# A change to a kernel

A Trainium2 kernel in raw Bass for eight cores. Each change is traced through the code before it is run; then its result is given, and at the end why.

## The kernel

This version passes the check below. Parts that the changes do not touch are left out, as marked.

~~~python
from contextlib import ExitStack
import concourse.bass as bass
from concourse import mybir
F32 = mybir.dt.float32
I32 = mybir.dt.int32
BF16 = mybir.dt.bfloat16
ALU = mybir.AluOpType
ACT = mybir.ActivationFunctionType
AX_X = mybir.AxisListType.X
CORES = 8
P = 128
HEADS = 16
DK = 64
DV = 128
TAPS = 4
SEQS = 2
PARTS = 2
TILES = SEQS * PARTS
SEQ = PARTS * P
TOKS = SEQS * SEQ
HALF_TOKS = SEQS * P
UNITS = 4
UH = HEADS // UNITS
# ... lines 24 to 32 left out
RSQRT_STEPS = 11
WARM_UPS = 16
RSQRT_MAGIC = float(0x5F3759DF)
LN_EPS = 1e-5
L2_EPS = 1e-6
RMS_EPS = 1e-5
Q_SCALE = DK ** -0.5
# ... lines 40 to 42 left out
ORDER = {
# ... lines 44 to 46 left out
    "tensor": """
# ... lines 48 to 50 left out
        proj.3.2>0 normsT.1>7 decay.1.1>3 kk.0.0>26 decay.1.2>7 kk.0.1>13 decay.1.3>4 kk.1.0>26 proj.3.3>7
        kk.1.1>01 qk.0.0>35 decay.2.0>4 ktok.0>2 qk.0.1>60 decay.2.1>1 norms.2>3 decay.2.2>5 gam>2 decay.2.3>6
        gate.0.0>0 vt.0.0>4 gate.0.1>7 decay.3.0>1 decay.3.1>0 vt.0.1>5 decay.3.2>4 normsT.2>6 decay.3.3>2
        kk.2.0>13 norms.3>0 kk.2.1>57 vt.0.2>6 gate.0.2>4 vt.0.3>2 normsT.3>0 vproj.1.0>1 kk.3.0>36 vproj.1.1>5
        kk.3.1>70 vproj.1.2>4 gate.0.3>2 vproj.1.3>1 qk.1.0>36 gate.1.0>5 qk.1.1>27 gate.1.1>0 ktok.1>4
        gate.1.2>5 qk.2.0>36 gate.1.3>0 qk.2.1>15 vt.1.0>2 qk.3.0>74 vt.1.1>0 Y32.0>3 vt.1.2>6 Y32.1>2 vt.1.3>1
        TY.0>5 WY.0>0 Y64.0.0>7 TY.1>4 Y64.0.1>3 W64.0.0>6 WY.1>2 y.0.0>51 W64.0.1>0 qk.3.1>74 Y64.1.0>3
        state.0>6 Y64.1.1>2 o.0.0>51 ks.0>03 W64.1.0>7 ktok.2>4 W64.1.1>6 y.0.1>25 y.1.0>10 o.0.1>37 qs.0>46
        state.1>2 turn.0.0>51 o.1.0>03 ks.1>72 Y32.2>4 attn.0.0>6 y.1.1>51 WY.2>0 TY.2>3 o.1.1>47 qs.1>26
        turn.0.1>51 Y64.2.0>0 vproj.2.0>3 Y64.2.1>4 vproj.2.1>7 attn.0.1>5 vproj.2.2>1 gate.2.0>2 vproj.2.3>6
        gate.2.1>0 turn.1.0>35 gate.2.2>2 W64.2.0>0 gate.2.3>7 attn.1.0>1 W64.2.1>3 Y32.3>5 ktok.3>2 vt.2.0>4
        vt.2.1>6 vt.2.2>7 TY.3>0 vt.2.3>1 turn.1.1>35 Y64.3.0>4 vproj.3.0>6 y.2.0>72 vproj.3.1>0 Y64.3.1>1
        vproj.3.2>3 state.2>5 vproj.3.3>4 o.2.0>72 ks.2>61 attn.1.1>0 WY.3>5 y.2.1>34 vt.3.0>7 W64.3.0>2
        vt.3.1>6 o.2.1>10 qs.2>53 y.3.0>47 W64.3.1>2 vt.3.2>6 turn.2.0>10 state.3>5 vt.3.3>3 o.3.0>47 gate.3.0>2
        ks.3>65 gate.3.1>3 gate.3.2>4 turn.2.1>72 gate.3.3>3 attn.2.0>1 y.3.1>04 attn.2.1>6 o.3.1>57 turn.3.0>23
        qs.3>10 attn.3.0>4 hT.0>6 up.0.0.0>5 logits.0>7 up.0.0.1>2 turn.3.1>31 up.0.0.2>0 up.0.1.0>4 up.0.1.1>6
        attn.3.1>5 up.0.1.2>7 down.0.0>2 up.0.2.0>3 down.0.1>10 up.0.2.1>4 up.0.2.2>6 up.0.3.0>5 hT.1>7
        up.0.3.1>2 logits.1>3 up.0.3.2>1 down.0.2>04 up.0.4.0>6 down.0.3>75 up.0.4.1>2 up.0.4.2>3 up.1.0.0>1
        up.1.0.1>0 down.0.4>47 up.1.0.2>5 up.1.1.0>6 up.1.1.1>2 down.1.0>3 up.1.1.2>1 up.1.2.0>0 up.1.2.1>4
        down.1.1>75 up.1.2.2>6 up.1.3.0>2 up.1.3.1>3 down.1.2>10 up.1.3.2>4 up.1.4.0>7 up.1.4.1>5 down.1.3>62
        up.1.4.2>3 down.1.4>10""",
    "scalar": """
        open proj.0.0 proj.0.1 ab proj.0.2 proj.0.3 vproj.0.0 proj.1.0 silu_k.0 proj.1.1 silu_q.0 proj.1.2
        vproj.0.1 proj.1.3 silu_k.1 norms.0 proj.2.0 vproj.0.2 silu_q.1 decay.0.0 proj.2.1 decay.0.1 proj.2.2
        decay.0.2 proj.2.3 norms.1 decay.0.3 proj.3.0 decay.1.0 proj.3.1 decay.1.1 proj.3.2 vproj.0.3 decay.1.2
        vsilu.0.0 decay.1.3 silu_k.2 silu_q.2 proj.3.3 vsilu.0.1 decay.2.0 silu_k.3 decay.2.1 silu_q.3 gate.0.0
        decay.2.2 vt.0.0 decay.2.3 gam decay.3.0 norms.2 decay.3.1 vt.0.1 gate.0.1 decay.3.2 decay.3.3 norms.3
        vt.0.2 gate.0.2 vproj.1.0 vt.0.3 vproj.1.1 vproj.1.2 gate.0.3 vproj.1.3 vsilu.1.0 gate.1.0 gate.1.1
        gate.1.2 vsilu.1.1 gate.1.3 vt.1.0 vt.1.1 Y32.0 vt.1.2 Y32.1 TY.0 vt.1.3 WY.0 Y64.0.0 TY.1 Y64.0.1
# ... lines 80 to 82 left out
        vsilu.2.0 vsilu.2.1 W64.2.1 Y32.3 vt.2.0 vt.2.1 vt.2.2 TY.3 vt.2.3 turn.1.1 Y64.3.0 vproj.3.0 y.2.0
        vproj.3.1 Y64.3.1 vproj.3.2 state.2 vproj.3.3 vsilu.3.0 o.2.0 squares.2.0 vsilu.3.1 WY.3 y.2.1 vt.3.0
        W64.3.0 vt.3.1 o.2.1 y.3.0 squares.2.1 W64.3.1 vt.3.2 state.3 vt.3.3 o.3.0 gate.3.0 squares.3.0 gate.3.1
        turn.2.0 gate.3.2 turn.2.1 gate.3.3 y.3.1 o.3.1 turn.3.0 squares.3.1 hT.0 up.0.0.0 logits.0 up.0.0.1
        turn.3.1 up.0.0.2 up.0.1.0 up.0.1.1 up.0.1.2 up.0.2.0 up.0.2.1 up.0.2.2 up.0.3.0 hT.1 up.0.3.1 up.0.3.2
        logits.1 up.0.4.0 up.0.4.1 up.0.4.2 up.1.0.0 up.1.0.1 up.1.0.2 up.1.1.0 up.1.1.1 up.1.1.2 up.1.2.0
        up.1.2.1 up.1.2.2 up.1.3.0 up.1.3.1 up.1.3.2 up.1.4.0 up.1.4.1 up.1.4.2""",
    "vector": """
        open ab conv.0.0 conv.0.1 log_decays.0 conv.0.2 log_decays.1 conv.0.3 log_decays.2 conv.1.0 log_decays.3
# ... lines 92 to 156 stand in the diff
    for word in ORDER[engine].split():
        name, *at = word.split(">")[0].split(".")
        out.append((name, *map(int, at)))
    return out
def banks_of():
    return [[int(b) for b in word.split(">")[1]] for word in ORDER["tensor"].split()]
def fills_of(step):
    what, *at = step
    by_parity = {"kk": 1, "qk": 1, "y": 1, "o": 1, "turn": 1, "ks": 0, "qs": 0}
# ... lines 166 to 169 left out
    if what == "down":
        return [(what, *at, e) for e in range(1 if at[1] == 0 else 2)]
    return [step]
def build_layer(nc, x, w_q, w_k, w_v, w_a, w_b, w_g, w_out, A_log, dt_bias, conv_q, conv_k, conv_v,
# ... lines 174 to 177 left out
    place, bank_of, before, held = {}, {}, {}, {}
# ... lines 179 to 186 left out
    with ExitStack() as ctx:
        def sb(name, shape, dt=F32):
            return ctx.enter_context(nc.sbuf_tensor(name, shape, dt))
        def sem(name):
            return ctx.enter_context(nc.semaphore(name))
        w_qk = sb("w_qk", [P, 2 * HEADS * DK])
        w_val = sb("w_val", [P, HEADS * DV])
        w_gate = sb("w_gate", [P, HEADS * DV])
# ... lines 195 to 214 left out
        xin = sb("xin", [P, TILES, P])
        xn = sb("xn", [P, TILES, P])
        xT = sb("xT", [P, TOKS])
        qkT = sb("qkT", [P, UNITS, 4, TOKS])
        eb = sb("eb", [P, UNITS, 4, 4, P])
        nt = sb("nt", [P, UNITS, 4, 4, P])
        vr = sb("vr", [P, 2, 4, 4, DV])
        sgate = sb("sgate", [P, 2, 4, 4, DV])
        vT = sb("vT", [P, UH, TOKS])
# ... lines 224 to 227 left out
        state = sb("state", [P, 2, 4, DV])
        ktok = [t[:, :, :].rearrange("p m (h d) -> p m h d", h=2) for t in (xn, sb("ktok", [P, 4, P]))]
        kscale = sb("kscale", [P, UNITS, SEQS, UH])
# ... lines 231 to 239 left out
        silu_of = nt[:, 0, :, :, :].rearrange("p g m t -> p (g m t)")[:, 0:4 * HALF_TOKS].rearrange("p (r t) -> p r t", r=4)
        hT = xT
        wexp = sb("wexp", [P, TILES, EXPERTS])
        sub_in = nc.dram_tensor("sub_in", (UNITS, PAIRS, SUBS, SUB, SUB), F32, kind="Internal").ap()
        sub_out = nc.dram_tensor("sub_out", (2, UNITS, PAIRS, SUBS, SUB, SUB), F32, kind="Internal").ap()
        def rows(name, n=HEADS):
            return sb(name, [P, TILES, n])[:, :, :]
        early = state[:, 0].rearrange("p m d -> p (m d)")
# ... lines 248 to 256 stand in the diff
        rt = [early[:, i * TILES * EXPERTS:(i + 1) * TILES * EXPERTS].rearrange("p (c e) -> p c e", c=TILES) for i in range(6)]
        rtmax, rtsum = sb("rtmax", [P, TILES])[:, :], sb("rtsum", [P, TILES])[:, :]
        banks = [ctx.enter_context(nc.psum_tensor(f"bank{i}", [P, TOKS], F32)) for i in range(8)]
        def bank(*key):
            return banks[bank_of[key]]
        filled = {k: sem(f"{k}_filled") for k in kinds}
        read = {k: sem(f"{k}_read") for k in kinds}
        def await_fill(eng, *key):
# ... lines 265 to 267 left out
        x_in, ab_in, small_in, con_in, qk0_in, qk_in, v0_in, gate_in, o_in, route_in = (
            sem(n) for n in ("x_in", "ab_in", "small_in", "con_in", "qk0_in", "qk_in", "v0_in", "gate_in",
                             "o_in", "route_in"))
        up_in, down_in = sem("up_in"), sem("down_in")
        decay_row_ready, x_normed, ab_args, ab_exps, g_ready = (
            sem(n) for n in ("decay_row_ready", "x_normed", "ab_args", "ab_exps", "g_ready"))
        proj_tap, vproj_tap, gm_ready, bars_ready, conv_done, vconv_done = (
            sem(n) for n in ("proj_tap", "vproj_tap", "gm_ready", "bars_ready", "conv_done", "vconv_done"))
        k_silu, q_silu, k_squares, q_squares, v_silu = (
            sem(n) for n in ("k_silu", "q_silu", "k_squares", "q_squares", "v_silu"))
        m_ready, r_ready, sub_stored, sub_loaded, inv_solved, inv_stored = (
            sem(n) for n in ("m_ready", "r_ready", "sub_stored", "sub_loaded", "inv_solved", "inv_stored"))
        blocks_in, right_in = ([sem(f"{n}{i}") for i in range(2)] for n in ("blocks_in", "right_in"))
        t_zeroed, kscaled, gamma_negated, o_squared, gated, w_o_scaled, units_set, neg_b_ready, weighed = (
            sem(n) for n in ("t_zeroed", "kscaled", "gamma_negated", "o_squared", "gated", "w_o_scaled", "units_set", "neg_b_ready", "weighed"))
# ... lines 283 to 288 stand in the diff
            return v.unsqueeze(3).broadcast_to([P, v.shape[1], v.shape[2], n])
        def by_pair(v):
            return v.rearrange("p (s k) t -> p s k t", s=SEQS)
        def flat(v):
            return v.rearrange("p m t -> p (m t)")
        def by_seq(v):
            return v.rearrange("p (s t) -> p s t", s=SEQS)
        def of_part(t, part):
            return t[:, SEQS * part:SEQS * (part + 1)]
# ... lines 298 to 304 left out
        with nc.Block() as block:
            @block.sync
            def _(sp):
# ... lines 308 to 310 left out
                cols = UH * DK
# ... lines 312 to 320 left out
                sp.dma_start(w_o[:, :, :], w_out.rearrange("(h d) n -> d h n", d=DV)).then_inc(o_in, 16)
                with nc.allow_non_contiguous_dma(reason="the router's weights are small"):
                    sp.dma_start(w_route[:, :], gate_w.rearrange("e h -> h e")).then_inc(route_in, 16)
                def sub_out_step(u):
                    await_read(sp, "kk", u, 1, 1)
# ... lines 326 to 345 left out
                def experts_in():
# ... lines 347 to 349 left out
                    await_fill(sp, "vproj", UNITS - 1, 3)
                    sp.dma_start(w_up2[:, 0:EXPERTS * INTER].rearrange("p (e i) -> p e i", e=EXPERTS), wu.rearrange("e h i -> h e i")).then_inc(up_in, 16)
                    sp.dma_start(w_up2[:, EXPERTS * INTER:], swu).then_inc(up_in, 16)
                    await_fill(sp, "gate", UNITS - 1, TILES - 1)
# ... lines 354 to 360 left out
                def store(h):
                    await_read(sp, "down", h, EXPERTS // 2, 1)
                    sp.dma_start(out.rearrange("s (c p) d -> p c s d", p=P)[:, h], xin[:, SEQS * h:SEQS * (h + 1), :]).then_inc(stored, 16)
                mine = {"experts_in": experts_in, "store": store, "sub_out": sub_out_step, "sub_in": sub_in_step, "sub_done": sub_done_step, "blocks": blocks_step}
# ... lines 365 to 369 left out
            def _(pe):
# ... lines 371 to 393 left out
                def gam():
                    claim("gam")
                    pe.wait_ge(g_ready, 1)
                    mm(bank("gam")[:, 0:SEQS * HEADS], le_mask, g_tok[:, SEQS:, :]).then_inc(filled["gam"], 1)
# ... lines 398 to 403 left out
                def decay(u, g):
# ... lines 405 to 409 left out
                    mm(bank("decay", u, g)[:, :], ident16, bars16[:, :].unsqueeze(1).broadcast_to([P, 4, P]),
                       start=False).then_inc(filled["decay"], 1)
# ... lines 412 to 417 left out
                def normsT(u):
# ... lines 419 to 422 left out
                    last.then_inc(filled["normsT"], 1)
# ... lines 424 to 433 left out
                def kk(u, part):
                    pe.wait_ge(k_silu, u + 1)
                    both_parities(("kk", u, part), u, part, lambda par, seq, k2, m: (head_T(u, k2, par, part, seq),) * 2)
                def qk(u, part):
# ... lines 438 to 445 left out
                def vt(u, g):
# ... lines 447 to 451 left out
                    last.then_inc(filled["vt"], 1)
                def gate(u, c):
                    claim("gate", u, c)
                    pe.wait_ge(gate_in, 16)
                    mm(bank("gate", u, c)[:, :], xT[:, tok_cols(c // SEQS, c % SEQS)],
                       w_gate[:, UH * DV * u:UH * DV * (u + 1)]).then_inc(filled["gate"], 1)
# ... lines 458 to 497 left out
                def ktok_(u):
# ... lines 499 to 501 left out
                    last.then_inc(filled["ktok"], 1)
                def y(u, part):
                    await_read(pe, "W64", u, part)
                    for par in range(2):
# ... lines 506 to 509 left out
                        else:
                            await_read(pe, "ks", u, par)
# ... lines 512 to 514 left out
                def state_(u):
                    claim("state", u)
                    await_read(pe, "ktok", u)
# ... lines 518 to 526 left out
                def o(u, part):
                    await_read(pe, "qk", u, part, 1)
# ... lines 529 to 543 left out
                def attn(u, part):
# ... lines 545 to 551 left out
                    last.then_inc(filled["attn"], 1)
# ... lines 553 to 561 left out
                def logits(h):
# ... lines 563 to 568 left out
                    last.then_inc(filled["logits"], 1)
                def up(h, i, j):
# ... lines 571 to 587 left out
                    last.then_inc(filled["up"], 1)
                def down(h, i):
                    pe.wait_ge(down_in, 16 * 6)
                    pe.wait_ge(down_zeroed, 1)
                    await_read(pe, "up", h, i, 2)
# ... lines 593 to 596 left out
                    for seq in range(SEQS):
# ... lines 598 to 605 left out
                        for e in range(2):
                            r = slice(HALF * e, HALF * (e + 1))
                            last = mm(bank("down", h, i, e)[:, t], z[r, 2, t], w_down[r, n, 2, :], start=False)
                            if seq == SEQS - 1:
                                last.then_inc(filled["down"], 1)
                    if i == 0:
                        last.then_inc(filled["down"], 1)
                mine = {"open": open_step, "ab": ab_, "gam": gam, "proj": proj, "decay": decay, "norms": norms, "normsT": normsT, "kk": kk, "qk": qk, "vproj": vproj,
# ... lines 614 to 620 left out
            def _(act):
# ... lines 622 to 635 left out
                def gam():
                    await_fill(act, "gam")
                    A.activation(gamma.rearrange("p s h -> p (s h)"), bank("gam")[:, 0:SEQS * HEADS], ACT.Exp).then_inc(read["gam"], 1)
# ... lines 639 to 645 left out
                def decay_exp(u, g):
                    await_fill(act, "decay", u, g)
                    A.activation(flat(eb[:, u, g]), bank("decay", u, g)[:, :], ACT.Exp).then_inc(read["decay"], 1)
# ... lines 649 to 657 left out
                def newest_taps_v(u, i):
# ... lines 659 to 661 left out
                    A.activation(vT[:, i, :], bank("vproj", u, i)[:, :], ACT.Copy,
                                 scale=taps_v[:, UH * u + i, TAPS - 1:TAPS]).then_inc(vproj_tap, 1)
# ... lines 664 to 667 left out
                def copy_v(u, g):
                    await_fill(act, "vt", u, g)
                    A.activation(flat(vr[:, u % 2, g]), bank("vt", u, g)[:, :], ACT.Copy).then_inc(read["vt"], 1)
# ... lines 671 to 714 left out
                def squares(u, part):
                    for par in range(2):
                        g = 2 * part + par
                        if part:
                            await_read(act, "qs", u, par)
# ... lines 720 to 725 left out
                    last.then_inc(o_squared, 1)
# ... lines 727 to 734 left out
                def route_exp(h):
                    await_read(act, "logits", h)
                    A.activation(of_part(rt[1], h), of_part(rt[0], h), ACT.Exp).then_inc(route_exps, 1)
                def silu_up(h, i, j):
                    m = place["up", h, i, j] - 1
                    rows_ = min(P, SHARED - P * j) if i == 0 else P
                    await_fill(act, "up", h, i, j)
                    if m >= 4:
                        act.wait_ge(read["up"], m - 3)
                    A.activation(silu_of[0:rows_, m % 4, :], bank("up", h, i, j)[0:rows_, 0:HALF_TOKS], ACT.Silu).then_inc(up_silu, 1)
                mine = {"open": open_step, "ab": ab_, "gam": gam, "proj": newest_taps_qk, "decay": decay_exp,
# ... lines 746 to 753 left out
            def _(dve):
                V = nc.vector
                steps = [0]
                def link(ins):
                    steps[0] += 1
                    ins.then_inc(dve_step, 1)
                    dve.wait_ge(dve_step, steps[0])
                chain = {}
                def chain_wait(name):
                    if name in chain:
                        dve.wait_ge(dve_step, chain[name])
                def chain_mark(name, ins):
                    steps[0] += 1
                    chain[name] = steps[0]
                    ins.then_inc(dve_step, 1)
                def rsqrt_step(y, z, tmp, k):
                    if k == 0:
                        return V.tensor_scalar(tmp.bitcast(I32), z.bitcast(I32), 1, None, ALU.logical_shift_right)
                    if k == 1:
                        return V.tensor_scalar(y.bitcast(I32), tmp.bitcast(I32), -1.0, RSQRT_MAGIC, ALU.mult, ALU.add)
                    if k % 3 == 2:
                        return V.tensor_tensor(tmp, y, y, ALU.mult)
                    if k % 3 == 0:
                        return V.scalar_tensor_tensor(out=tmp, in0=tmp, scalar=-0.5, in1=z, op0=ALU.mult, op1=ALU.mult)
                    return V.scalar_tensor_tensor(out=y, in0=tmp, scalar=1.5, in1=y, op0=ALU.add, op1=ALU.mult)
# ... lines 779 to 781 left out
                def layernorm():
# ... lines 783 to 790 left out
                    var, rstd, tmp = (ln_tmp[:, i, :] for i in range(3))
# ... lines 792 to 811 left out
                def log_decays(k):
# ... lines 813 to 815 left out
                    chain_wait("log_decays")
                    def series(n):
                        return lambda: V.scalar_tensor_tensor(out=t3, in0=t3, scalar=1.0 / n, in1=t2, op0=ALU.add, op1=ALU.mult)
                    ins = [
                        lambda: V.tensor_scalar(t1, e_a, 2.0, None, ALU.add),
# ... lines 821 to 825 left out
                        lambda: V.scalar_tensor_tensor(out=t3, in0=t3, scalar=1.0, in1=t1, op0=ALU.add, op1=ALU.mult),
                        lambda: V.tensor_scalar(lin, lin, 0.0, None, ALU.max),
                        lambda: V.scalar_tensor_tensor(out=t3, in0=t3, scalar=2.0, in1=lin, op0=ALU.mult, op1=ALU.add),
                        lambda: V.tensor_tensor(g_tok, t3, every_tile(decay_row[:, :]), ALU.mult),
                        lambda: V.tensor_scalar(t2, e_b, 1.0, None, ALU.add),
                        lambda: V.reciprocal(t2, t2),
                        lambda: V.tensor_scalar(beta_tok, t2, 2.0, None, ALU.mult)][k]()
                    if k == 15:
                        ins.then_inc(g_ready, 1)
                    else:
                        chain_mark("log_decays", ins)
                def conv(what, u, i, dst, t, tap_done):
# ... lines 838 to 840 left out
                    for d in range(2, TAPS):
                        ins = V.scalar_tensor_tensor(out=dst[:, :, d:], in0=src[:, :, 0:SEQ - d], scalar=t[:, TAPS - 1 - d:TAPS - d],
                                                     in1=dst[:, :, d:], op0=ALU.mult, op1=ALU.add)
                        if d < TAPS - 1:
                            link(ins)
                    ins.then_inc(read[what], 1)
                def conv_qk(u, i):
                    conv("proj", u, i, qkT[:, u, i, :], (taps_k if i < 2 else taps_q)[:, 2 * u + i % 2, :], proj_tap)
                def conv_v(u, i):
                    conv("vproj", u, i, vT[:, i, :], taps_v[:, UH * u + i, :], vproj_tap)
                def of_unit(t, u):
                    return t[:, :, UH * u:UH * (u + 1)]
                def norms(u):
                    await_fill(dve, "normsT", u)
                    z = z_qk[:, u]
                    V.tensor_scalar(z.rearrange("p c (i h) -> p c i h", h=2),
# ... lines 857 to 863 stand in the diff
                                           op0=ALU.mult, op1=ALU.mult).then_inc(neg_b_ready, 1)
                def kk(u, part):
                    for par in range(2):
                        g = 2 * part + par
                        await_fill(dve, "kk", u, part, par)
                        dve.wait_ge(weighed, 4 * u + g + 1)
# ... lines 870 to 887 stand in the diff
                def solve(pair, j, k):
                    rows_, cols = j + 1, SUB - 1 - j
                    n, w = sub_n[pair], sub_w[pair]
                    prod = sub_t[pair].rearrange("p a b -> p (a b)")[:, 0:rows_ * cols].rearrange("p (a b) -> p a b", a=rows_)
                    if j == 0 and k == 0:
                        dve.wait_ge(units_set, 2 * pair + 2)
                        dve.wait_ge(sub_loaded, 16 * (pair + 1))
                    chain_wait(f"solve{pair}")
                    if k == 0:
                        chain_mark(f"solve{pair}", V.tensor_tensor(prod, w[:, 0:rows_, j].unsqueeze(2).broadcast_to([P, rows_, cols]),
                                                                   n[:, j, j + 1:].unsqueeze(1).broadcast_to([P, rows_, cols]), ALU.mult))
                        return
                    ins = V.tensor_tensor(w[:, 0:rows_, j + 1:], w[:, 0:rows_, j + 1:], prod, ALU.add)
                    if j < SUB - 2:
                        chain_mark(f"solve{pair}", ins)
                    else:
                        ins.then_inc(inv_solved, 1)
                def sub_done(pair):
                    dve.wait_ge(inv_solved, 2 * pair + 1)
                    V.tensor_copy(sub_t[pair], sub_w[pair].rearrange("p a b -> p b a")).then_inc(inv_solved, 1)
                def qk(u, part):
# ... lines 909 to 914 left out
                    for par in range(2):
                        e = flat(eb[:, u, 2 * part + par])
                        await_fill(dve, "qk", u, part, par)
                        V.scalar_tensor_tensor(out=e, in0=bank("qk", u, part, par)[:, :], scalar=-1.0, in1=e, op0=ALU.mult,
                                               op1=ALU.mult).then_inc(read["qk"], 1)
                def ktok_use(u):
                    dve.wait_ge(kscaled, 2 * u + 2)
                    await_fill(dve, "ktok", u)
                    V.tensor_tensor(ktok[u % 2].rearrange("p m h d -> p (m h) d"),
                                    bank("ktok", u)[:, :].rearrange("p (n d) -> p n d", d=DK),
                                    kscale[:, u].rearrange("p s h -> p (s h)").unsqueeze(2).broadcast_to([P, 2 * UH, DK]),
                                    ALU.mult).then_inc(read["ktok"], 1)
                def from_state(what, u, t):
                    for par in range(2):
                        g = 2 + par
                        await_fill(dve, what, u, par)
                        if what == "ks":
                            dve.wait_ge(r_ready, 4 * u + g + 1)
                            dve.wait_ge(gamma_negated, 1)
                        else:
                            await_read(dve, "o", u, 1, par)
                        for m, (seq, k2) in enumerate(pairs_of):
                            h = UH * u + 2 * k2 + par
                            v = vr[:, u % 2, g, m, :]
# ... lines 939 to 965 stand in the diff
                            last = V.scalar_tensor_tensor(out=v, in0=v, scalar=o_fac[:, u, SEQS * part + seq, h:h + 1],
                                                          in1=sgate[:, u % 2, g, m, :], op0=ALU.mult, op1=ALU.mult)
                        last.then_inc(gated, 1)
                def attn(u, part):
                    await_fill(dve, "attn", u, part)
                    if u:
                        await_read(dve, "attn", u - 1, part)
                    to = flat(of_part(xin, part))
                    V.tensor_tensor(to, bank("attn", u, part)[:, 0:HALF_TOKS], to, ALU.add).then_inc(read["attn"], 1)
                def hidden_norm(h, k):
                    tiles = range(SEQS * h, SEQS * (h + 1))
                    var, rstd, tmp = (ln_tmp[:, i, SEQS * h:SEQS * (h + 1)] for i in range(3))
                    chain_wait("ln")
                    if k == 0:
                        await_read(dve, "attn", UNITS - 1, h)
                        for c in tiles:
                            ins = V.bn_stats(stats[:, c, :], xin[:, c, :])
                    elif k == 1:
                        for c in tiles:
                            ins = V.bn_aggr(mv[:, c, :], stats[:, c, :])
                    elif k == 2:
                        ins = V.tensor_scalar(var, of_part(mv, h)[:, :, 1], LN_EPS, None, ALU.add)
                    elif k < RSQRT_STEPS + 3:
                        ins = rsqrt_step(rstd, var, tmp, k - 3)
# ... lines 990 to 993 left out
                    chain_mark("ln", ins)
                def over_experts(v):
                    return v.unsqueeze(2).broadcast_to([P, SEQS, EXPERTS])
                def logits(h, k):
                    top = of_part(rtmax, h)
                    scores = bank("logits", h)[:, 0:SEQS * EXPERTS].rearrange("p (c e) -> p c e", c=SEQS)
                    if k == 0:
                        await_fill(dve, "logits", h)
                        chain_mark("route", V.tensor_reduce(out=top, in_=scores, axis=AX_X, op=ALU.max))
                    else:
                        chain_wait("route")
                        V.tensor_tensor(of_part(rt[0], h), scores, over_experts(top), ALU.subtract).then_inc(read["logits"], 1)
                def route(h, k):
# ... lines 1007 to 1011 left out
                    chain_wait("route")
# ... lines 1013 to 1019 left out
                    chain_mark("route", [
# ... lines 1021 to 1024 left out
                        both(first, first, second, ALU.add), both(first, first, p, ALU.mult), row(total, first, ALU.add),
                        lambda: V.tensor_scalar(total, total, 1e-20, None, ALU.add), lambda: V.reciprocal(total, total),
                        both(weights, first, over_experts(total), ALU.mult)][k]())
                def up(h, i, j):
                    m = place["up", h, i, j] - 1
                    rows_ = min(P, SHARED - P * j) if i == 0 else P
                    await_fill(dve, "up", h, i, j)
                    dve.wait_ge(up_silu, m + 1)
                    if i >= 2:
                        await_fill(dve, "down", h, i - 2, min(i - 2, 1))
                    V.tensor_tensor(z_of[0:rows_, h, i % 2, j, :], bank("up", h, i, j)[0:rows_, HALF_TOKS:], silu_of[0:rows_, m % 4, :],
                                    ALU.mult).then_inc(read["up"], 1)
                def down(h, i):
                    if i == 0:
                        await_fill(dve, "down", h, i, 0)
                        to = flat(of_part(xin, h))
                        V.tensor_tensor(to, bank("down", h, i, 0)[:, 0:HALF_TOKS], to, ALU.add).then_inc(read["down"], 1)
                        return
                    chain_wait("route")
                    for e in range(2):
                        await_fill(dve, "down", h, i, e)
                        dve.wait_ge(read["down"], place["down", h, i, e] - 1)
                        for seq in range(SEQS):
                            c = SEQS * h + seq
                            n = 2 * (i - 1) + e
                            last = V.scalar_tensor_tensor(out=xin[:, c, :], in0=bank("down", h, i, e)[:, P * seq:P * (seq + 1)],
                                                          scalar=wexp[:, c, n:n + 1], in1=xin[:, c, :], op0=ALU.mult, op1=ALU.add)
                        last.then_inc(read["down"], 1)
                mine = {"open": open_step, "ab": decay_args, "log_decays": log_decays, "conv": conv_qk, "vconv": conv_v, "normsT": norms, "factor": factor,
                        "kk": kk, "w_o": scale_w_o, "solve": solve, "sub_done": sub_done,
                        "qk": qk, "ktok": ktok_use, "ks": lambda u: from_state("ks", u, neg_gamma),
                        "qs": lambda u: from_state("qs", u, gamma), "sums": sums,
                        "gating": gating, "attn": attn, "hnorm": hidden_norm, "logits": logits, "route": route, "up": up, "down": down}
                for what, *at in steps_of("vector"):
                    if what in mine:
                        mine[what](*at)
            @block.gpsimd
            def _(pool):
                G = nc.gpsimd
                G.memset(y64[:, 0:P // HALF, :], 0.0).then_inc(warm_up_set, 1)
                pool.wait_ge(con_in, 16)
# ... lines 1066 to 1071 stand in the diff
                    G.memset(sub_w[pair], 0.0).then_inc(units_set, 1)
                    pool.wait_ge(units_set, 2 * pair + 1)
                    G.memset(sub_w[pair].rearrange("p a b -> p (a b)")[:, 0:area:SUB + 1], 1.0).then_inc(units_set, 1)
                def gam():
                    await_read(pool, "gam")
                    G.tensor_scalar(neg_gamma, gamma, -1.0, None, ALU.mult).then_inc(gamma_negated, 1)
                def experts_in():
                    await_fill(pool, "gate", UNITS - 1, TILES - 1)
                    pool.wait_ge(r_ready, 4 * UNITS)
                    for lo in (0, HALF):
                        last = G.memset(w_down[lo:lo + HALF - REST, 0:EXPERTS // 2, 2, :], 0.0)
                    last.then_inc(down_zeroed, 1)
                def gm_step(u, g):
                    n = place["decay", u, g]
                    if n == 1:
                        pool.wait_ge(g_ready, 1)
                    if n > 2:
                        pool.wait_ge(filled["decay"], n - 2)
                    part, par = g // 2, g % 2
                    G.tensor_tensor(by_pair(gm[:, (n - 1) % 2]), le_mask.unsqueeze(1).unsqueeze(1).broadcast_to([P, SEQS, 2, P]),
                                    over_cols(at_unit(g_tok, u, part, par), P), ALU.mult).then_inc(gm_ready, 1)
                def add_tap(dst, buffer, done):
                    dst, src = by_seq(dst), by_seq(buffer)
                    G.tensor_tensor(dst[:, :, 1:], dst[:, :, 1:], src[:, :, 0:SEQ - 1], ALU.add).then_inc(done, 1)
                def conv_add(u, i):
                    await_read(pool, "proj", u, i)
                    add_tap(qkT[:, u, i, :], squares_of(u)[:, i, :], conv_done)
                def vconv_add(u, i):
                    await_read(pool, "vproj", u, i)
                    add_tap(vT[:, i, :], flat(vr[:, u % 2, i]), vconv_done)
                def weigh(u, g):
                    pool.wait_ge(neg_b_ready, u + 1)
                    await_read(pool, "decay", u, g)
                    e = by_pair(eb[:, u, g])
                    G.tensor_tensor(e, e, over_cols(at_unit(neg_b, u, g // 2, g % 2), P), ALU.mult).then_inc(weighed, 1)
                def lengthen(u, g):
                    part, par = g // 2, g % 2
                    await_read(pool, "vt", u, g)
# ... lines 1110 to 1116 stand in the diff
def layout_constants():
    import numpy as np
    i = np.arange(P)[:, None]
    j = np.arange(P)[None, :]
    parts = [i == j, i <= j, i > j, i // HALF == np.arange(SUB)[None, :]]
    return np.ascontiguousarray(np.concatenate(parts, axis=1).astype(np.float32))
_INS = ["L0_attn_x", "L0_attn_w_q", "L0_attn_w_k", "L0_attn_w_v", "L0_attn_w_a", "L0_attn_w_b", "L0_attn_w_g",
        "L0_attn_w_out", "L0_attn_A_log", "L0_attn_dt_bias", "L0_attn_conv_q", "L0_attn_conv_k", "L0_attn_conv_v",
# ... lines 1125 to 1148 left out
~~~

## The check

Each version is built for the chip and then run in the instruction-level simulator with its race detector on. The run must end, and the outputs must be finite and agree with the reference within bounds. A version can fail by a data race, a semaphore race, a deadlock, NaN or inf, wrong values, a read of memory that it has not written, or a refusal by the build. The simulator fills memory that was never written with NaN and refuses most reads of bytes that still belong to an earlier tile.

## Change 1, to the kernel above

~~~diff
--- before.py
+++ after.py
@@ -92,65 +92,52 @@
         vconv.0.0 log_decays.4 w_o log_decays.5 conv.1.1 log_decays.6 log_decays.7 log_decays.8 log_decays.9
         log_decays.10 log_decays.11 log_decays.12 conv.1.2 log_decays.13 vconv.0.1 log_decays.14 conv.1.3
         log_decays.15 log_decays.16 log_decays.17 log_decays.18 conv.2.0 normsT.0 vconv.0.2 conv.2.1 conv.2.2
-        conv.2.3 normsT.1 conv.3.0 factor.0.0 conv.3.1 kk.0.0 conv.3.2 kk.0.1 vconv.0.3 kk.1.0 factor.0.1
-        factor.0.2 factor.0.3 kk.1.1 factor.0.4 qk.0.0 factor.0.5 ktok.0 factor.0.6 factor.0.7 factor.0.8 qk.0.1
-        conv.3.3 factor.0.9 factor.0.10 factor.0.11 factor.0.12 solve.0.0.0 sums.0.0.0 solve.0.0.1 solve.0.1.0
-        solve.0.1.1 solve.0.2.0 solve.0.2.1 solve.0.3.0 solve.0.3.1 solve.0.4.0 solve.0.4.1 solve.0.5.0
-        solve.0.5.1 solve.0.6.0 solve.0.6.1 solve.0.7.0 solve.0.7.1 solve.0.8.0 solve.0.8.1 solve.0.9.0
-        solve.0.9.1 solve.0.10.0 solve.0.10.1 solve.0.11.0 solve.0.11.1 solve.0.12.0 solve.0.12.1 solve.0.13.0
-        solve.0.13.1 solve.0.14.0 solve.0.14.1 solve.0.15.0 solve.0.15.1 solve.0.16.0 solve.0.16.1 solve.0.17.0
-        solve.0.17.1 solve.0.18.0 solve.0.18.1 solve.0.19.0 normsT.2 solve.0.19.1 solve.0.20.0 solve.0.20.1
-        solve.0.21.0 solve.0.21.1 solve.0.22.0 solve.0.22.1 kk.2.0 solve.0.23.0 solve.0.23.1 kk.2.1 solve.0.24.0
-        solve.0.24.1 solve.0.25.0 normsT.3 solve.0.25.1 factor.1.0 solve.0.26.0 factor.1.1 solve.0.26.1
-        factor.1.2 solve.0.27.0 factor.1.3 solve.0.27.1 vconv.1.0 solve.0.28.0 kk.3.0 solve.0.28.1 factor.1.4
-        solve.0.29.0 vconv.1.1 solve.0.29.1 factor.1.5 solve.0.30.0 kk.3.1 solve.0.30.1 vconv.1.2 sub_done.0
-        qk.1.0 vconv.1.3 qk.1.1 ktok.1 qk.2.0 solve.1.0.0 factor.1.6 solve.1.0.1 factor.1.7 solve.1.1.0
-        factor.1.8 solve.1.1.1 qk.2.1 solve.1.2.0 factor.1.9 solve.1.2.1 factor.1.10 solve.1.3.0 qk.3.0
-        solve.1.3.1 factor.1.11 solve.1.4.0 factor.1.12 solve.1.4.1 solve.1.5.0 solve.1.5.1 solve.1.6.0
+        conv.2.3 normsT.1 conv.3.0 factor.0.0 conv.3.1 kk.0.0 conv.3.2 kk.0.1 vconv.0.3 kk.1.0 factor.0.1 factor.0.2
+        factor.0.3 kk.1.1 factor.0.4 qk.0.0 factor.0.5 ktok.0 factor.0.6 factor.0.7 factor.0.8 qk.0.1 conv.3.3
+        factor.0.9 factor.0.10 factor.0.11 solve.0.0.0 solve.0.0.1 solve.0.1.0 solve.0.1.1 solve.0.2.0 solve.0.2.1
+        solve.0.3.0 solve.0.3.1 solve.0.4.0 solve.0.4.1 solve.0.5.0 solve.0.5.1 solve.0.6.0 solve.0.6.1 solve.0.7.0
+        solve.0.7.1 solve.0.8.0 solve.0.8.1 solve.0.9.0 solve.0.9.1 solve.0.10.0 solve.0.10.1 solve.0.11.0
+        solve.0.11.1 solve.0.12.0 solve.0.12.1 solve.0.13.0 solve.0.13.1 solve.0.14.0 solve.0.14.1 solve.0.15.0
+        solve.0.15.1 solve.0.16.0 solve.0.16.1 solve.0.17.0 solve.0.17.1 solve.0.18.0 solve.0.18.1 solve.0.19.0
+        normsT.2 solve.0.19.1 solve.0.20.0 solve.0.20.1 solve.0.21.0 solve.0.21.1 solve.0.22.0 solve.0.22.1 kk.2.0
+        solve.0.23.0 solve.0.23.1 kk.2.1 solve.0.24.0 solve.0.24.1 solve.0.25.0 normsT.3 solve.0.25.1 factor.1.0
+        solve.0.26.0 factor.1.1 solve.0.26.1 factor.1.2 solve.0.27.0 factor.1.3 solve.0.27.1 vconv.1.0 solve.0.28.0
+        kk.3.0 solve.0.28.1 factor.1.4 solve.0.29.0 vconv.1.1 solve.0.29.1 factor.1.5 solve.0.30.0 kk.3.1
+        solve.0.30.1 vconv.1.2 sub_done.0 qk.1.0 vconv.1.3 qk.1.1 ktok.1 qk.2.0 solve.1.0.0 factor.1.6 solve.1.0.1
+        factor.1.7 solve.1.1.0 factor.1.8 solve.1.1.1 qk.2.1 solve.1.2.0 factor.1.9 solve.1.2.1 factor.1.10
+        solve.1.3.0 qk.3.0 solve.1.3.1 solve.1.4.0 factor.1.11 solve.1.4.1 solve.1.5.0 solve.1.5.1 solve.1.6.0
         solve.1.6.1 solve.1.7.0 solve.1.7.1 solve.1.8.0 solve.1.8.1 solve.1.9.0 solve.1.9.1 solve.1.10.0
         solve.1.10.1 solve.1.11.0 solve.1.11.1 solve.1.12.0 solve.1.12.1 solve.1.13.0 solve.1.13.1 solve.1.14.0
         solve.1.14.1 solve.1.15.0 solve.1.15.1 solve.1.16.0 solve.1.16.1 solve.1.17.0 solve.1.17.1 solve.1.18.0
         solve.1.18.1 solve.1.19.0 solve.1.19.1 solve.1.20.0 solve.1.20.1 solve.1.21.0 solve.1.21.1 solve.1.22.0
         solve.1.22.1 solve.1.23.0 qk.3.1 solve.1.23.1 solve.1.24.0 solve.1.24.1 solve.1.25.0 solve.1.25.1
         solve.1.26.0 solve.1.26.1 solve.1.27.0 solve.1.27.1 solve.1.28.0 solve.1.28.1 solve.1.29.0 ks.0 ktok.2
-        solve.1.29.1 sums.0.0.1 solve.1.30.0 sums.0.0.2 solve.1.30.1 sums.0.0.3 sub_done.1 sums.0.0.4 sums.0.0.5
-        sums.0.0.6 sums.0.0.7 sums.0.0.8 sums.0.0.9 sums.0.0.10 sums.0.0.11 sums.0.0.12 sums.0.0.13 sums.0.0.14
-        gating.0.0 sums.0.1.0 qs.0 ks.1 sums.0.1.1 sums.0.1.2 attn.0.0 sums.0.1.3 sums.0.1.4 sums.0.1.5
-        sums.0.1.6 sums.0.1.7 sums.0.1.8 sums.0.1.9 sums.0.1.10 sums.0.1.11 sums.0.1.12 sums.0.1.13 sums.0.1.14
-        sums.1.0.0 gating.0.1 sums.1.0.1 sums.1.0.2 sums.1.0.3 sums.1.0.4 sums.1.0.5 sums.1.0.6 qs.1 sums.1.0.7
-        sums.1.0.8 sums.1.0.9 sums.1.0.10 sums.1.0.11 sums.1.0.12 sums.1.0.13 vconv.2.0 sums.1.0.14 attn.0.1
-        sums.1.1.0 gating.1.0 sums.1.1.1 vconv.2.1 sums.1.1.2 vconv.2.2 sums.1.1.3 vconv.2.3 sums.1.1.4
-        sums.1.1.5 sums.1.1.6 sums.1.1.7 sums.1.1.8 sums.1.1.9 attn.1.0 sums.1.1.10 sums.1.1.11 sums.1.1.12
-        sums.1.1.13 sums.1.1.14 sums.2.0.0 gating.1.1 ktok.3 vconv.3.0 vconv.3.1 vconv.3.2 vconv.3.3 ks.2
-        attn.1.1 sums.2.0.1 sums.2.0.2 sums.2.0.3 sums.2.0.4 sums.2.0.5 sums.2.0.6 sums.2.0.7 sums.2.0.8
-        sums.2.0.9 sums.2.0.10 sums.2.0.11 sums.2.0.12 sums.2.0.13 sums.2.0.14 gating.2.0 sums.2.1.0 qs.2
-        sums.2.1.1 sums.2.1.2 sums.2.1.3 sums.2.1.4 sums.2.1.5 sums.2.1.6 sums.2.1.7 sums.2.1.8 sums.2.1.9
-        sums.2.1.10 sums.2.1.11 sums.2.1.12 sums.2.1.13 sums.2.1.14 gating.2.1 ks.3 sums.3.0.0 sums.3.0.1
-        sums.3.0.2 sums.3.0.3 sums.3.0.4 sums.3.0.5 sums.3.0.6 attn.2.0 sums.3.0.7 sums.3.0.8 sums.3.0.9
-        sums.3.0.10 sums.3.0.11 sums.3.0.12 sums.3.0.13 sums.3.0.14 sums.3.1.0 gating.3.0 attn.2.1 qs.3 attn.3.0
-        hnorm.0.0 hnorm.0.1 hnorm.0.2 hnorm.0.3 hnorm.0.4 hnorm.0.5 hnorm.0.6 hnorm.0.7 hnorm.0.8 sums.3.1.1
-        hnorm.0.9 sums.3.1.2 hnorm.0.10 sums.3.1.3 hnorm.0.11 sums.3.1.4 hnorm.0.12 sums.3.1.5 hnorm.0.13
-        sums.3.1.6 hnorm.0.14 sums.3.1.7 sums.3.1.8 sums.3.1.9 sums.3.1.10 sums.3.1.11 sums.3.1.12 sums.3.1.13
-        sums.3.1.14 gating.3.1 up.0.0.0 logits.0.0 logits.0.1 route.0.0 route.0.1 route.0.2 route.0.3 route.0.4
+        solve.1.29.1 sums.0.0 solve.1.30.0 solve.1.30.1 sub_done.1 gating.0.0 qs.0 ks.1 sums.0.1 attn.0.0 gating.0.1
+        sums.1.0 qs.1 vconv.2.0 attn.0.1 gating.1.0 sums.1.1 vconv.2.1 vconv.2.2 vconv.2.3 attn.1.0 gating.1.1
+        ktok.3 vconv.3.0 vconv.3.1 vconv.3.2 vconv.3.3 ks.2 attn.1.1 sums.2.0 gating.2.0 qs.2 sums.2.1 gating.2.1
+        ks.3 sums.3.0 attn.2.0 gating.3.0 attn.2.1 qs.3 attn.3.0 hnorm.0.0 hnorm.0.1 hnorm.0.2 hnorm.0.3 hnorm.0.4
+        hnorm.0.5 hnorm.0.6 hnorm.0.7 hnorm.0.8 sums.3.1 hnorm.0.9 hnorm.0.10 hnorm.0.11 hnorm.0.12 hnorm.0.13
+        hnorm.0.14 gating.3.1 up.0.0.0 logits.0.0 logits.0.1 route.0.0 route.0.1 route.0.2 route.0.3 route.0.4
         route.0.5 route.0.6 up.0.0.1 route.0.7 route.0.8 route.0.9 route.0.10 up.0.0.2 route.0.11 up.0.1.0
         route.0.12 up.0.1.1 route.0.13 route.0.14 attn.3.1 route.0.15 hnorm.1.0 route.0.16 hnorm.1.1 route.0.17
         hnorm.1.2 up.0.1.2 route.0.18 hnorm.1.3 route.0.19 hnorm.1.4 down.0.0 hnorm.1.5 hnorm.1.6 hnorm.1.7
         hnorm.1.8 up.0.2.0 hnorm.1.9 hnorm.1.10 hnorm.1.11 hnorm.1.12 down.0.1 hnorm.1.13 up.0.2.1 hnorm.1.14
-        up.0.2.2 up.0.3.0 logits.1.0 up.0.3.1 logits.1.1 up.0.3.2 down.0.2 route.1.0 route.1.1 route.1.2
-        route.1.3 route.1.4 route.1.5 down.0.3 up.0.4.0 route.1.6 up.0.4.1 route.1.7 route.1.8 up.0.4.2
-        route.1.9 route.1.10 up.1.0.0 route.1.11 route.1.12 route.1.13 up.1.0.1 route.1.14 route.1.15 route.1.16
-        route.1.17 down.0.4 route.1.18 up.1.0.2 route.1.19 up.1.1.0 up.1.1.1 down.1.0 up.1.1.2 up.1.2.0 up.1.2.1
-        down.1.1 up.1.2.2 up.1.3.0 up.1.3.1 down.1.2 up.1.3.2 up.1.4.0 up.1.4.1 down.1.3 up.1.4.2 down.1.4""",
+        up.0.2.2 up.0.3.0 logits.1.0 up.0.3.1 logits.1.1 up.0.3.2 down.0.2 route.1.0 route.1.1 route.1.2 route.1.3
+        route.1.4 route.1.5 down.0.3 up.0.4.0 route.1.6 up.0.4.1 route.1.7 route.1.8 up.0.4.2 route.1.9 route.1.10
+        up.1.0.0 route.1.11 route.1.12 route.1.13 up.1.0.1 route.1.14 route.1.15 route.1.16 route.1.17 down.0.4
+        route.1.18 up.1.0.2 route.1.19 up.1.1.0 up.1.1.1 down.1.0 up.1.1.2 up.1.2.0 up.1.2.1 down.1.1 up.1.2.2
+        up.1.3.0 up.1.3.1 down.1.2 up.1.3.2 up.1.4.0 up.1.4.1 down.1.3 up.1.4.2 down.1.4""",
     "gpsimd": """
         set_units.0 conv_add.0.0 conv_add.0.1 conv_add.0.2 conv_add.0.3 conv_add.1.0 vconv_add.0.0 conv_add.1.1
-        conv_add.1.2 vconv_add.0.1 conv_add.1.3 decay.0.0 decay.0.1 conv_add.2.0 decay.0.2 vconv_add.0.2
-        decay.0.3 weigh.0.0 decay.1.0 weigh.0.1 decay.1.1 weigh.0.2 decay.1.2 weigh.0.3 decay.1.3 weigh.1.0
-        conv_add.2.1 weigh.1.1 conv_add.2.2 weigh.1.2 conv_add.2.3 weigh.1.3 decay.2.0 conv_add.3.0 decay.2.1
-        vconv_add.0.3 decay.2.2 conv_add.3.1 decay.2.3 conv_add.3.2 set_units.1 decay.3.0 conv_add.3.3 decay.3.1
-        decay.3.2 vt.0.0 decay.3.3 gam vt.0.1 weigh.2.0 weigh.2.1 weigh.2.2 weigh.2.3 vt.0.2 weigh.3.0 weigh.3.1
-        vt.0.3 weigh.3.2 vconv_add.1.0 weigh.3.3 vconv_add.1.1 vconv_add.1.2 vconv_add.1.3 vt.1.0 vt.1.1 vt.1.2
-        vt.1.3 vconv_add.2.0 vconv_add.2.1 vconv_add.2.2 vconv_add.2.3 vt.2.0 vt.2.1 vt.2.2 vt.2.3 vconv_add.3.0
-        vconv_add.3.1 vconv_add.3.2 vconv_add.3.3 vt.3.0 vt.3.1 vt.3.2 vt.3.3 experts_in""",
+        conv_add.1.2 vconv_add.0.1 conv_add.1.3 decay.0.0 decay.0.1 conv_add.2.0 decay.0.2 vconv_add.0.2 decay.0.3
+        weigh.0.0 decay.1.0 weigh.0.1 decay.1.1 weigh.0.2 decay.1.2 weigh.0.3 decay.1.3 weigh.1.0 conv_add.2.1
+        weigh.1.1 conv_add.2.2 weigh.1.2 conv_add.2.3 weigh.1.3 decay.2.0 conv_add.3.0 decay.2.1 vconv_add.0.3
+        decay.2.2 conv_add.3.1 decay.2.3 conv_add.3.2 set_units.1 decay.3.0 conv_add.3.3 decay.3.1 decay.3.2 vt.0.0
+        decay.3.3 gam vt.0.1 weigh.2.0 weigh.2.1 weigh.2.2 weigh.2.3 vt.0.2 weigh.3.0 weigh.3.1 vt.0.3 weigh.3.2
+        vconv_add.1.0 weigh.3.3 vconv_add.1.1 vconv_add.1.2 vconv_add.1.3 vt.1.0 vt.1.1 vt.1.2 vt.1.3 root.0.0
+        root.0.1 root.1.0 vconv_add.2.0 vconv_add.2.1 vconv_add.2.2 vconv_add.2.3 root.1.1 vt.2.0 vt.2.1 vt.2.2
+        vt.2.3 vconv_add.3.0 vconv_add.3.1 vconv_add.3.2 vconv_add.3.3 vt.3.0 vt.3.1 vt.3.2 vt.3.3 root.2.0 root.2.1
+        experts_in root.3.0 root.3.1""",
 }
 def steps_of(engine):
     out = []
@@ -248,9 +235,11 @@
         ab_arg, ab_exp = (early[:, i * TILES * 2 * HEADS:(i + 1) * TILES * 2 * HEADS].rearrange("p (c n) -> p c n", c=TILES) for i in range(2))
         lin, t1, t2, t3 = (early[:, i * TILES * HEADS:(i + 1) * TILES * HEADS].rearrange("p (c n) -> p c n", c=TILES) for i in range(4, 8))
         g_tok, beta_tok, m_tok, neg_b = (rows(n) for n in ("g_tok", "beta_tok", "m_tok", "neg_b"))
-        z_qk, rs_qk, tmp_qk = (sb(n, [P, UNITS, TILES, 2 * UH]) for n in ("z_qk", "rs_qk", "tmp_qk"))
+        z_qk = sb("z_qk", [P, UNITS, TILES, 2 * UH])
+        rs_k, tmp_k = (sb(n, [P, UNITS, TILES, UH]) for n in ("rs_k", "tmp_k"))
+        minus_half = sb("minus_half", [P, SEQS, UH])[:, :, :]
         gamma, neg_gamma = (sb(n, [P, SEQS, HEADS])[:, :, :] for n in ("gamma", "neg_gamma"))
-        o_ssq, o_fac, o_z, o_tmp = (sb(n, [P, UNITS, TILES, UH]) for n in ("o_ssq", "o_fac", "o_z", "o_tmp"))
+        o_ssq, o_fac, o_z = (sb(n, [P, UNITS, TILES, UH]) for n in ("o_ssq", "o_fac", "o_z"))
         stats = sb("stats", [P, TILES, 6])
         mv = sb("mv", [P, TILES, 2])
         ln_tmp = sb("ln_tmp", [P, 3, TILES])
@@ -283,6 +272,7 @@
         h_normed, route_exps, up_silu, down_zeroed, warm_up_set, stored = (
             sem(n) for n in ("h_normed", "route_exps", "up_silu", "down_zeroed", "warm_up_set", "stored"))
         dve_step = sem("dve_step")
+        q_floor, o_z_ready, o_fac_ready, half_set = (sem(n) for n in ("q_floor", "o_z_ready", "o_fac_ready", "half_set"))
         def at_unit(t, u, part, par):
             return t[:, SEQS * part:SEQS * (part + 1), UH * u + par:UH * (u + 1):2]
         def over_cols(v, n):
@@ -857,7 +847,8 @@
                                     bank("normsT", u)[:, :].rearrange("p (c i r) -> p c i r", c=TILES, i=4)[:, :, :, 0:2], L2_EPS, None,
                                     ALU.add).then_inc(read["normsT"], 1)
                     await_read(dve, "normsT", u)
-                    rk = tmp_qk[:, u, :, 0:UH]
+                    rk = tmp_k[:, u]
+                    V.tensor_scalar(z[:, :, UH:], z[:, :, UH:], RMS_EPS / Q_SCALE ** 2, None, ALU.mult).then_inc(q_floor, 1)
                     link(V.reciprocal(rk, z[:, :, 0:UH]))
                     chain_wait("log_decays")
                     V.scalar_tensor_tensor(out=of_unit(neg_b, u), in0=rk, scalar=-1.0, in1=of_unit(beta_tok, u),
@@ -870,18 +861,15 @@
                         V.tensor_tensor(flat(nt[:, u, g]), bank("kk", u, part, par)[:, :], flat(eb[:, u, g]), ALU.mult).then_inc(read["kk"], 1)
                 def factor(pair, k):
                     units = slice(2 * pair, 2 * pair + 2)
-                    z, rs, tmp = (t[:, units].rearrange("p u c n -> p (u c n)") for t in (z_qk, rs_qk, tmp_qk))
+                    z, rs, tmp = z_qk[:, units, :, 0:UH], rs_k[:, units], tmp_k[:, units]
                     if k == 0:
                         dve.wait_ge(neg_b_ready, 2 * pair + 2)
                     chain_wait("factor")
                     if k < RSQRT_STEPS:
                         chain_mark("factor", rsqrt_step(rs, z, tmp, k))
-                    elif k == RSQRT_STEPS:
-                        scaled_q = rs_qk[:, units, :, UH:].rearrange("p u c h -> p (u c) h")
-                        chain_mark("factor", V.tensor_scalar(scaled_q, scaled_q, Q_SCALE, None, ALU.mult))
                     else:
                         for u in (2 * pair, 2 * pair + 1):
-                            V.tensor_tensor(of_unit(m_tok, u), z_qk[:, u, :, 0:UH], rs_qk[:, u, :, 0:UH], ALU.mult).then_inc(m_ready, 1)
+                            V.tensor_tensor(of_unit(m_tok, u), z_qk[:, u, :, 0:UH], rs_k[:, u], ALU.mult).then_inc(m_ready, 1)
                 def scale_w_o():
                     dve.wait_ge(o_in, 32)
                     V.tensor_scalar(w_o[:, :, :], w_o[:, :, :], norm_col[:, 0:1], None, ALU.mult).then_inc(w_o_scaled, 1)
@@ -939,27 +927,16 @@
                             last = V.scalar_tensor_tensor(out=v, in0=bank(what, u, par)[:, P * m:P * (m + 1)], scalar=t[:, seq, h:h + 1],
                                                           in1=v, op0=ALU.mult, op1=ALU.add)
                         last.then_inc(read[what], 1)
-                def sums(u, part, k):
-                    a, z, f, tmp, ssq = (of_part(t, part) for t in (rs_qk[:, u, :, UH:], o_z[:, u], o_fac[:, u], o_tmp[:, u], o_ssq[:, u]))
-                    chain_wait(f"sums{part}")
-                    if k == 0:
-                        chain_wait("factor")
-                        ins = V.tensor_tensor(z, a, a, ALU.mult)
-                    elif k == 1:
-                        dve.wait_ge(o_squared, 2 * u + part + 1)
-                        ins = V.tensor_tensor(z, z, ssq, ALU.mult)
-                    elif k == 2:
-                        ins = V.tensor_scalar(z, z, 1.0 / DV, RMS_EPS, ALU.mult, ALU.add)
-                    elif k < RSQRT_STEPS + 3:
-                        ins = rsqrt_step(f, z, tmp, k - 3)
-                    else:
-                        ins = V.tensor_tensor(f, f, a, ALU.mult)
-                    chain_mark(f"sums{part}", ins)
+                def sums(u, part):
+                    dve.wait_ge(o_squared, 2 * u + part + 1)
+                    dve.wait_ge(q_floor, u + 1)
+                    V.scalar_tensor_tensor(out=of_part(o_z[:, u], part), in0=of_part(o_ssq[:, u], part), scalar=1.0 / DV,
+                                           in1=of_part(z_qk[:, u, :, UH:], part), op0=ALU.mult, op1=ALU.add).then_inc(o_z_ready, 1)
                 def gating(u, part):
                     for par in range(2):
                         g = 2 * part + par
                         await_read(dve, "gate", u, SEQS * part + 1)
-                        chain_wait(f"sums{part}")
+                        dve.wait_ge(o_fac_ready, 2 * u + part + 1)
                         for m, (seq, k2) in enumerate(pairs_of):
                             h = 2 * k2 + par
                             v = vr[:, u % 2, g, m, :]
@@ -1066,6 +1043,8 @@
                 G.tensor_copy(ident16[:, :], ident).then_inc(bars_ready, 1)
                 G.tensor_scalar(bars16[:, :], gt_mask, NO_DECAY, None, ALU.mult).then_inc(bars_ready, 1)
                 G.memset(tinv[0:SUB, :, :, SUB:HALF], 0.0).then_inc(t_zeroed, 1)
+                G.memset(minus_half, -0.5).then_inc(half_set, 1)
+                pool.wait_ge(half_set, 1)
                 def set_units(pair):
                     if pair:
                         await_read(pool, "proj", UNITS - 1, 3)
@@ -1110,7 +1089,10 @@
                     pool.wait_ge(m_ready, u + 1)
                     v = by_pair(vr[:, u % 2, g])
                     G.tensor_tensor(v, v, over_cols(at_unit(m_tok, u, part, par), DV), ALU.mult).then_inc(r_ready, 1)
-                mine = {"set_units": set_units, "gam": gam, "experts_in": experts_in, "decay": gm_step, "weigh": weigh, "conv_add": conv_add, "vconv_add": vconv_add, "vt": lengthen}
+                def root(u, part):
+                    pool.wait_ge(o_z_ready, 2 * u + part + 1)
+                    G.tensor_tensor(of_part(o_fac[:, u], part), of_part(o_z[:, u], part), minus_half, ALU.pow).then_inc(o_fac_ready, 1)
+                mine = {"root": root, "set_units": set_units, "gam": gam, "experts_in": experts_in, "decay": gm_step, "weigh": weigh, "conv_add": conv_add, "vconv_add": vconv_add, "vt": lengthen}
                 for what, *at in steps_of("gpsimd"):
                     if what in mine:
                         mine[what](*at)
~~~

### Trace

1. The diff, hunk by hunk.
 - `ORDER["vector"]`: `factor.*.12` is gone, and the 15 `sums.u.part.k` steps per pair become one `sums.u.part`. `ORDER["gpsimd"]` gains `root.u.part` at five places.
 - Allocation: `rs_qk`, `tmp_qk` and `o_tmp` go. `rs_k` and `tmp_k` ([P,4,4,4]) and `minus_half` ([P,2,4]) come.
 - Semaphores: `q_floor`, `o_z_ready`, `o_fac_ready`, `half_set`.
 - `norms`: the q half of `z_qk` is scaled in place, and `rk` moves to `tmp_k`.
 - `factor`: k half only, no Q_SCALE step, and `m_tok` reads `rs_k`.
 - `sums`: one instruction writing `o_z`. `gating` waits on `o_fac_ready`.
 - Pool: a memset of `minus_half`, a wait, and `root` writing `o_fac` by `ALU.pow`.

2. Algebra. The old factor was f = a · rsqrt(a²·ssq/DV + RMS_EPS), with a = Q_SCALE · z_q^(-1/2). That equals (ssq/DV + RMS_EPS·z_q/Q_SCALE²)^(-1/2). The new code scales z_q by `RMS_EPS / Q_SCALE ** 2`, adds `1.0 / DV` times ssq, and raises the sum to -0.5. The two agree, and z_q includes L2_EPS, so the base is positive. Values close.

3. `norms(u)`. Does the in-place scaling race? The first write increments `read["normsT"]`, and `await_read(dve, "normsT", u)` follows before the scaling. The reciprocal reads columns 0:4 while the scaling touches 4:8, so the bytes are disjoint. `sums` reads columns 4:8 after `dve.wait_ge(q_floor, u + 1)`. q_floor is incremented once per unit, in the order normsT.0, 1, 2, 3. Closed.

4. `factor`. With RSQRT_STEPS = 11, k = 0..10 are rsqrt steps and k = 11 takes the else branch. The order has `factor.0.0` to `factor.0.11` and `factor.1.0` to `factor.1.11`: complete. `tmp_k` held `rk`, whose reader increments `neg_b_ready`, and k = 0 waits `2 * pair + 2`. `chain_wait("factor")` orders the rest, including `rs_k` before `m_tok`. The operands are [P,2,4,4] with three free dims; all are SBUF tensors starting at partition 0. The u step of z is 32 = 4·8, so u and c fold into one dim if folded. Whether `scalar_tensor_tensor` takes three unfolded free dims, the Trainium skill does not say outright. It does name a layout of three 3-D patterns for this engine's two-source op.

5. Pool operands. `minus_half` is written, then `pool.wait_ge(half_set, 1)` stands before any `root`, which covers the skill's GPSIMD warning that consecutive Pool instructions are not a barrier between cores. `o_z` and `o_fac` are SBUF. `root(u, part)` waits `o_z_ready >= 2u+part+1`, incremented by `sums` in the order 0.0, 0.1, 1.0, 1.1, 2.0, 2.1, 3.0, 3.1. The roots stand in that same order. Counts match, one producer each.

6. With `gating` now depending on Pool's place in its queue, can any gating wait on a root stuck behind work that needs DVE further on? First trips:
 - `gating.0.0` needs o_fac_ready 1, from `root.0.0` after Pool's `vt.1.3`. ACT's `vt.1.3` stands before `WY.0`, long before unit 0's squares. `m_ready >= 2` comes from `factor.0.11`, earlier on DVE. Passes.
 - `gating.0.1` needs `root.0.1`, which needs `sums.0.1`, earlier on DVE. Passes.
 - `gating.1.0` needs `root.1.0`, which needs `sums.1.0`, earlier on DVE. Passes.
 - `gating.1.1` needs `root.1.1`, behind `vconv_add.2.3`. That needs `vconv.2.3`, which DVE issues before `gating.1.1`. Passes.

7. Does `root.1.0` in front of `vconv_add.2.0` close a loop through ACT, whose order there is partly left out? `vconv.2.0` already stood behind the old `sums.1.0.1`, which waited for the same `o_squared` 3. So that square cannot depend on `vconv_add.2.0`. Closed.

8. `gating.2.0`. DVE order: `ks.2 attn.1.1 sums.2.0 gating.2.0 qs.2 sums.2.1 gating.2.1`. The wait is `dve.wait_ge(o_fac_ready, 2 * u + part + 1)` = 5. The fifth increment is `root.2.0`. Pool order: `root.1.1 vt.2.0 ... vconv_add.3.3 vt.3.0 vt.3.1 vt.3.2 vt.3.3 root.2.0`. So Pool must first pass `vt.3.2` and `vt.3.3`.

9. `lengthen(3, 2)` does `await_read(pool, "vt", u, g)`. `read["vt"]` is incremented by ACT's `copy_v`, one per step, and (3,2) is the 15th in both the tensor and the scalar order. ACT order: `vt.3.0 W64.3.0 vt.3.1 o.2.1 y.3.0 squares.2.1 W64.3.1 vt.3.2 state.3 vt.3.3`. So the 15th increment comes only after ACT passes `squares.2.1`.

10. `squares(2, 1)` has part = 1, so `if part: await_read(act, "qs", u, par)` runs. `read["qs"]` is incremented by DVE in `from_state("qs", ...)`, at `last.then_inc(read[what], 1)`, two per unit. Units 0 and 1 give 4, and unit 2 needs 5 and 6. Those come from `qs.2`, which stands after `gating.2.0` on DVE.

11. The cycle: DVE `gating.2.0` waits for Pool `root.2.0`. Pool is held at `vt.3.2`, waiting for ACT's `vt.3.2`. ACT is held at `squares.2.1`, waiting for DVE's `qs.2`. DVE's `qs.2` is behind `gating.2.0`. Can any link be skipped? Each block emits its steps in list order, and a `wait_ge` holds that engine's later instructions. The skill's PSUM page states the ScalarE, VectorE and GpSimdE queues are strict FIFO. Did this cycle exist before? The old `gating.2.0` waited on `chain_wait("sums0")`, a DVE count, and had no Pool link. The new wait adds the missing edge.

12. Remaining places. `root.2.1` needs `sums.2.1`, behind the same block. `experts_in` and `root.3.0` come after it. SBUF shrinks: two tensors of 512 bytes per partition become two of 256, `o_tmp` goes, and `minus_half` adds 32 bytes. No space question.

13. Weighing. Algebra, allocation, initialisation and semaphore counts close. Legality of `pow` on Pool and of the three-dim operands is a small residual risk of a build refusal. The loop of steps 8 to 11 depends on no timing and rests on printed orders and waits only. Forecast: the run stops in unit 2, with DVE at `gating.2.0`, Pool at `vt.3.2` and ACT at `squares.2.1` waiting on one another.

Verdict before the run: it deadlocks (chance of passing: 3 in 100).

### Result

The version deadlocked.

~~~text
DeadlockException: Deadlock detected!
simulate(): machine quiescent with 30 timeline(s) still parked — deadlock:
  core 0 I-139: parked on SemWait { wait: SyncWait { sync_type: semaphore, id: 111, ant_name: Some("gate_filled"), wait_mode: sem_ge_imm, wait_value: Some(16), wait_reg: None }, receive_overhead_ns: 0 }
  core 0 I-1645: parked on SemWait { wait: SyncWait { sync_type: semaphore, id: 200, ant_name: Some("gated"), wait_mode: sem_ge_imm, wait_value: Some(9), wait_reg: None }, receive_overhead_ns: 29 }
  core 0 I-2589: parked on SemWait { wait: SyncWait { sync_type: semaphore, id: 151, ant_name: Some("qs_read"), wait_mode: sem_ge_imm, wait_value: Some(5), wait_reg: None }, receive_overhead_ns: 8 }
[cut]
~~~

## Trying a fix

Step 11 found this cycle. I-2589, parked on `qs_read` 5, is the ACT wait of `squares.2.1`; I-1645, `gated` 9, likely PE's `turn.2.0`, starves behind `gating.2.0`. The message is cut. `root.2.0` must precede Pool's unit 3 `vt` steps but follow `vconv_add.3.1`, which `vsilu.3.0` likely needs.

~~~diff
--- before.py
+++ after.py
@@ -137,5 +137,5 @@
         vconv_add.1.0 weigh.3.3 vconv_add.1.1 vconv_add.1.2 vconv_add.1.3 vt.1.0 vt.1.1 vt.1.2 vt.1.3 root.0.0
         root.0.1 root.1.0 vconv_add.2.0 vconv_add.2.1 vconv_add.2.2 vconv_add.2.3 root.1.1 vt.2.0 vt.2.1 vt.2.2
-        vt.2.3 vconv_add.3.0 vconv_add.3.1 vconv_add.3.2 vconv_add.3.3 vt.3.0 vt.3.1 vt.3.2 vt.3.3 root.2.0 root.2.1
+        vt.2.3 vconv_add.3.0 vconv_add.3.1 vconv_add.3.2 vconv_add.3.3 root.2.0 vt.3.0 vt.3.1 vt.3.2 vt.3.3 root.2.1
         experts_in root.3.0 root.3.1""",
 }
~~~

ACT passes `squares.2.0` before its `vt.3.0`, and PE passes `ks.2` and `attn.1.1` before its own, so `sums.2.0` needs no later Pool step. The order of roots and the counts stay. `root.2.1` can stay: `vt.3.3` precedes `turn.2.1` on PE and ACT. `experts_in` before `root.3.0` needs `gate.3.3`, behind `turn.2.1` only. Left-out waits, or wrong values or a race in the part never reached, are the remaining risk, and a small one. Chance of passing: 88 in 100.

The patched version failed with a data race.

~~~text
RaceCondition: Serialization hazard (Pool instruction with Q7 core 0 writing SBUF partitions 64-79 then Pool instruction with Q7 core 4 writing SBUF partitions 64-79): the earlier instruction is Pool instruction #103 and engine Pool is only synchronized with Pool instructions through #101 when the current instruction issues; two Q7 cores both reading, or both writing, the same 16 SBUF partitions at the same time can corrupt data and hang the Pool engine (seen on trn2 hardware). Make the Pool engine wait for the earlier instruction's completion before it issues the current one.
Earlier instruction:
I-4273 :  PL Memset out=[dt.float32@w_gate_set+131328:[[2048, 16], [384, 4], [1, 128]]] mode=Const constant=0  update:S[down_zeroed]++1
Current instruction:
[cut]
~~~

### A second try, on top of the first

The first fault is gone: Pool now passes `root.2.0` and reaches `experts_in`; a second fault that the deadlock hid now shows. I-4273, Pool #103, is the second memset of `experts_in`. Its offset 131328 is 64 * 2048 + 256, so it starts at partition 64 and covers 16. Cores are counted from the start partition, so core 0 writes 64-79. The current instruction's text is cut, but `root.3.0` comes next; it covers all 128 partitions, so core 4 writes 64-79. Its wait, `o_z_ready` 7, does not imply `down_zeroed`. The change's `root.3.0` after `experts_in` set this off: formerly `experts_in` was last on Pool. Pool must wait for that memset. Moving the roots would leave the same pair to order the other way. No other printed Pool step starts above partition 0.

~~~diff
--- before.py
+++ after.py
@@ -1061,4 +1061,5 @@
                         last = G.memset(w_down[lo:lo + HALF - REST, 0:EXPERTS // 2, 2, :], 0.0)
                     last.then_inc(down_zeroed, 1)
+                    pool.wait_ge(down_zeroed, 1)
                 def gm_step(u, g):
                     n = place["decay", u, g]
~~~

`down_zeroed` gains its one count from that memset, so the wait is met without any other engine and adds no cycle. The memset at partition 0 uses core 0 on partitions 0-15, as `root.3.0` does, so it needs none. Toward `root.2.1`, the memsets are ordered through `gating.2.1` and likely `turn.2.1` before `gate.3.3`. What remains is a fault in the outputs or in the last steps, which the race report may have cut off. Chance of passing: 90 in 100.

The patched version passed the check.

The run confirms both edits together; the wait was never tested alone, and the patched version was not run on a chip. They cure both faults and keep the roots on Pool. "must precede Pool's unit 3 `vt` steps" is too strong: between `vt.3.1` and `vt.3.2` also breaks the printed cycle. Pool's `vt.3.0` and `vt.3.1` now wait for `sums.2.0`. "behind `turn.2.1` only" is false: `gate.3.2` and others also precede `gate.3.3`.

## Why change 1 failed

For the deadlock, each block emits its steps in list order, so the order strings decide the case. The Trainium skill's PSUM page agrees: the ScalarE, VectorE and GpSimdE queues are strict FIFO. Before the change `chain_wait(f"sums{part}")` waited on DVE's own work, so `gating` had no Pool edge. The same waits would be expected to hang a chip too (not run).

The second fault has another rule. A Pool compute instruction counts its Q7 cores from the start partition of its operand, so instructions with different start partitions can reach the same 16 partitions by different cores. Two cores writing the same 16 partitions at once is a real hazard on trn2. Before the change the pair did not exist, because `experts_in` ended Pool's list.

The trace in hindsight. The forecast of a deadlock was right, by the real cause. Steps 8 to 11 decided it, and their counts (5, the 15th, 4 then 5) recompute correctly.

Step 1 is false in "gains `root.u.part` at five places": there are four groups, `root.0.0 root.0.1 root.1.0`, `root.1.1`, `root.2.0 root.2.1` and `root.3.0 root.3.1`. Nothing rests on it.

Step 6 leaned on left-out lines for "long before unit 0's squares". The patched version ran to its end, so no wait of units 0 and 1 closes a loop.

Step 5 recalled the warning about Pool's cores but applied it only to `minus_half`. Step 12 named `experts_in` and `root.3.0` only as steps after `root.2.1` and did not ask where the memsets of `experts_in` start. The second fault stood there, and the trace missed it.

The patched version still has `ALU.pow` on Pool and the three-dim `factor` operands, so the doubt of step 13 is settled for the check, not for a chip.

To carry over. When a step of a hand-ordered in-order queue moves to another engine, take each new wait and follow everything queued ahead of its producer there, through the other engines' orders, for a wait on work that stands behind the new waiter.
